# A change to a kernel

A Trainium2 kernel in Tile. Each change is traced through the code before it is run; then its result is given, and at the end why.

## The inputs

From the reference program:

~~~python
kernel_name = 'mk_conv_preact_d4_conv_nhwc192_e1f59c'
~~~

The reference program's inputs, by name, type and shape:

~~~text
x: float32 [8, 56, 56, 192]
L0_conv_p_w: float32 [576, 192]
L0_conv_p_b: float32 [576]
L0_conv_q_w: float32 [576, 192]
L0_conv_q_b: float32 [576]
L0_conv_v_w: float32 [576, 192]
L0_conv_v_b: float32 [576]
L0_conv_o_w: float32 [192, 576]
L0_conv_o_b: float32 [192]
L0_conv_slope: float32 [1, 576]
L0_conv_t1_w0: float32 [32, 1]
L0_conv_t1_b0: float32 [32]
L0_conv_t1_ws: float32 [3, 32, 32]
L0_conv_t1_bs: float32 [3, 32]
L0_conv_t1_wo: float32 [576, 32]
L0_conv_t1_bo: float32 [576]
L0_conv_t2_w0: float32 [32, 1]
L0_conv_t2_b0: float32 [32]
L0_conv_t2_ws: float32 [3, 32, 32]
L0_conv_t2_bs: float32 [3, 32]
L0_conv_t2_wo: float32 [576, 32]
L0_conv_t2_bo: float32 [576]
L1_conv_qkv_w: float32 [576, 192]
L1_conv_qkv_b: float32 [576]
L1_conv_proj_w: float32 [192, 192]
L1_conv_proj_b: float32 [192]
L1_conv_bias_table: float32 [169, 6]
L2_conv_w: float32 [3, 3, 1, 192]
L2_conv_b: float32 [192]
L3_conv_in_proj_w: float32 [768, 192]
L3_conv_conv_w: float32 [384, 1, 3, 3]
L3_conv_conv_b: float32 [384]
L3_conv_x_proj_w: float32 [4, 44, 384]
L3_conv_dt_w: float32 [4, 384, 12]
L3_conv_dt_b: float32 [4, 384]
L3_conv_A_logs: float32 [1536, 16]
L3_conv_Ds: float32 [1536]
L3_conv_ln_g: float32 [384]
L3_conv_ln_b: float32 [384]
L3_conv_out_proj_w: float32 [192, 384]
~~~

## The kernel

This version passes the check below. Parts that the changes do not touch are left out, as marked.

~~~python
from contextlib import ExitStack
import concourse.bass as bass
import concourse.tile as tile
from concourse import mybir
from concourse._compat import with_exitstack
F32 = mybir.dt.float32
AF = mybir.ActivationFunctionType
ALU = mybir.AluOpType
AX = mybir.AxisListType
PSUM = bass.MemoryType.PSUM
DRAM = bass.MemoryType.DRAM
H = W = 56
L = H * W
C = 192
CP = 96
D1 = 576
CH = 448
NCH = L // CH
TT = 112
WS, SHIFT, NH, HD = 7, 3, 6, 32
PT_ = WS * 2 * WS
DI, NS, R = 384, 16, 12
ND = DI // 128
NG = 2
NP = NS // NG
SLAB, SLAB_F = 10048, 2688
PACE = 0.95
@with_exitstack
def model(ctx: ExitStack, tc: tile.TileContext, a: dict, out: bass.AP):
    nc = tc.nc
    B = out.shape[0]
    const = ctx.enter_context(tc.tile_pool(name="const", bufs=1))
    dram = ctx.enter_context(tc.tile_pool(name="dram", bufs=1, space=DRAM))
    def load_const(pool, name, eng=None):
        t = pool.tile(list(a[name].shape), F32, name=name + "_sb")
        (eng or nc.sync).dma_start(out=t, in_=a[name])
        return t
    ident = load_const(const, "ident")
    gmat = load_const(const, "gmat")
    eps5 = const.tile([128, 1], F32, name="eps5")
    nc.vector.memset(eps5, 1e-5)
    stats0 = const.tile([CP, B, 2, 2], F32, name="stats0")
    ext = [dram.tile([D1, TT], F32, name=f"ext{i}") for i in range(2)]
    qv_d = [dram.tile([L, D1], F32, name=f"qv{b}") for b in range(B)]
    o_d = [[dram.tile([L, D1], F32, name=f"o{i}_{b}") for b in range(B)] for i in range(2)]
    x1_d, x2_d, x3_d = ([dram.tile([C, L], F32, name=f"x{i}_{b}") for b in range(B)] for i in (1, 2, 3))
    z_d = [dram.tile([128, ND, L], F32, name=f"z{b}") for b in range(B)]
    xc_d, bc_d = (
        [[dram.tile(shape, F32, name=f"{n}{o}_{b}") for b in range(B)] for o in range(2)]
        for n, shape in (("xc", [128, ND, L]), ("bc", [64, L]))
    )
    dl_d = [[dram.tile([128, ND, L], F32, name=f"dl{s}_{b}") for b in range(B)] for s in range(4)]
    bmask_d = dram.tile([PT_, 4, 6, PT_], F32, name="bmask_d")
    dg2_d = dram.tile([CP, 2, 9, CP], F32, name="dg2_d")
    dg3_d = dram.tile([128, ND, 9, 128], F32, name="dg3_d")
    def blocks(ap):
        return ap.rearrange("(k p) l -> p k l", p=CP)
    def group_stats(x, sp, ps, mean_out, rstd_out):
        st = sp.tile([CP, 2, NCH, 6], F32, name="gn_st")
        mv = sp.tile([CP, 2, 2], F32, name="gn_mv")
# ... lines 61 to 64 left out
        pm = ps.tile([128, 512], F32, name="ps_gn", tag="ps")
        nc.tensor.matmul(pm[:CP, 0:2], gmat, mv[:, :, 0], start=True, stop=True)
        nc.vector.tensor_copy(mean_out, pm[:CP, 0:2])
        dm = sp.tile([CP, 2], F32, name="gn_dm")
# ... lines 69 to 71 left out
        pv = ps.tile([128, 512], F32, name="ps_gn", tag="ps")
        nc.tensor.matmul(pv[:CP, 0:2], gmat, dm, start=True, stop=True)
        sd = sp.tile([CP, 2], F32, name="gn_sd")
        nc.scalar.activation(sd, pv[:CP, 0:2], AF.Sqrt, bias=eps5[:CP])
        nc.vector.reciprocal(rstd_out, sd)
    def normalize(dst, src, mean, rstd):
        nc.vector.tensor_scalar(dst, src, mean, rstd, ALU.subtract, ALU.mult)
    with tc.tile_pool(name="rpe", bufs=2) as rp, tc.tile_pool(name="rpe_ps", bufs=2, space=PSUM) as rps:
        pos = load_const(rp, "pos")
        slope = load_const(rp, "slope")
        nc.vector.tensor_scalar(slope, slope, 0.0, 1.0, ALU.max, ALU.min)
        nc.vector.tensor_scalar(slope, slope, 1.0 - 0.95, 0.95, ALU.mult, ALU.add)
        zeros = rp.tile([CP, W - 1], F32, name="zeros")
        nc.vector.memset(zeros, 0.0)
        decay = rp.tile([CP, 6, TT], F32, name="decay")
        nc.vector.memset(decay, 1.0)
        for c in range(6):
            nc.vector.tensor_tensor_scan(
# ... lines 90 to 93 left out
                ALU.mult,
                ALU.add,
            )
            nc.vector.tensor_copy(decay[:, c, 0 : W - 1], decay[:, c, 2 * W - 2 : W - 1 : -1])
        for i in range(2):
# ... lines 99 to 101 left out
            h = rp.tile([32, TT], F32, name="rpe_h")
            nc.vector.tensor_scalar(h, pos, w0, b0, ALU.mult, ALU.add)
            nc.vector.tensor_scalar_max(h, h, 0.0)
            for j in range(3):
                ph = rps.tile([128, 512], F32, name="ps_rpe")
                nc.tensor.matmul(ph[:32, :TT], ws[:, j, :], h, start=True, stop=True)
                h = rp.tile([32, TT], F32, name="rpe_h")
                nc.vector.tensor_scalar(h, ph[:32, :TT], bs[:, j : j + 1], 0.0, ALU.add, ALU.max)
            ea = rp.tile([CP, 6, TT], F32, name="rpe_ea")
            for c in range(6):
                pa = rps.tile([128, 512], F32, name="ps_rpe")
# ... lines 113 to 117 left out
    with (
        tc.tile_pool(name="qv_w", bufs=1) as wp,
        tc.tile_pool(name="qv", bufs=2) as sp,
        tc.tile_pool(name="qv_ps", bufs=2, space=PSUM) as ps,
        tc.tile_pool(name="qv_ps4", bufs=6, space=PSUM) as ps4,
    ):
        wqv = wp.tile([CP + 1, 2, 2 * D1], F32, name="wqv")
        nc.sync.dma_start(out=wqv[:CP, 0, :], in_=a["wqv"][0:CP])
        nc.sync.dma_start(out=wqv[:, 1, :], in_=a["wqv"][CP : 2 * CP + 1])
        for b in range(B):
            x = sp.tile([CP, 2, L], F32, name="x0")
            nc.sync.dma_start(out=x, in_=blocks(a["x"][b]))
            group_stats(x, sp, ps, stats0[:, b, :, 0], stats0[:, b, :, 1])
            xn = sp.tile([CP + 1, 2, L], F32, name="xn0")
# ... lines 132 to 134 left out
            for g in range(NCH):
                qv = sp.tile([TT, 4, D1], F32, name="qv")
                for t in range(4):
                    tok = slice((4 * g + t) * TT, (4 * g + t + 1) * TT)
                    sl = sp.tile([TT, 2 * D1], F32, name="sl", bufs=3)
                    for n in range(3):
                        pq = ps4.tile([TT, 384], F32, name="ps_qv")
# ... lines 142 to 149 left out
    NB = min(4, B)
    TC = 24
    G = NB * (H // 2)
    with (
        tc.tile_pool(name="tz", bufs=3) as sp,
        tc.tile_pool(name="tz_t", bufs=1) as tp,
        tc.tile_pool(name="tz_ps", bufs=8, space=PSUM) as ps,
    ):
        tm = [tp.tile([TT, TC, TT], F32, name=f"tm{i}") for i in range(3)]
# ... lines 159 to 161 left out
        for b0 in range(0, B, NB):
            for ax in range(2):
                def view(d, half, c0):
                    if ax == 0:
                        v = d.rearrange("(h w u) c -> u h w c", h=H, u=2)
                        return v[half, :, :, c0 : c0 + CP]
                    v = d.rearrange("(h u w) c -> u w h c", u=2, w=W)
                    return v[half, :, :, c0 : c0 + CP]
                for c0 in range(0, D1, CP):
                    x = sp.tile([TT, G, CP], F32, name="tzx")
# ... lines 172 to 177 left out
                    for c1 in range(0, CP, TC):
# ... lines 179 to 186 left out
                        for c2 in range(0, TC, 4):
                            po = ps.tile([TT, 4, G], F32, name="ps_tz")
                            for c in range(4):
                                nc.tensor.matmul(
                                    po[:, c, :], t[:, c2 + c, :], x[:, :, c1 + c2 + c], start=True, stop=True
                                )
                            cs = slice(c1 + c2, c1 + c2 + 4)
                            copy = nc.vector.tensor_copy if (c2 // 4) % 2 else nc.scalar.copy
                            copy(
                                x[:, :, cs].rearrange("p (b g) c -> p b g c", b=NB)[:, :, ::-1, :],
                                po.rearrange("p c (b g) -> p b g c", b=NB),
                            )
                    for b in range(NB):
                        for u in range(2):
                            nc.gpsimd.dma_start(
                                out=view(o_d[ax][b0 + b], 1 - u, c0),
                                in_=x[u * W : (u + 1) * W, b * 28 : (b + 1) * 28, :],
                            )
    with (
        tc.tile_pool(name="w", bufs=1) as wp,
        tc.tile_pool(name="sc", bufs=2) as sp,
        tc.tile_pool(name="bc", bufs=NP) as bcp,
        tc.tile_pool(name="ps_a", bufs=2, space=PSUM) as psa,
        tc.tile_pool(name="ps_y", bufs=1, space=PSUM) as psy,
        tc.tile_pool(name="ps", bufs=2, space=PSUM) as ps,
    ):
        p_b, o_b, qkv_b, pr_b = (load_const(wp, n) for n in ("p_b", "o_b", "qkv_b", "pr_b"))
        cb2, cb3, dt_b = (load_const(wp, n) for n in ("cb2", "cb3", "dt_b"))
        ln_g, ln_b, w_out, w_dt = (load_const(wp, n) for n in ("ln_g", "ln_b", "w_out", "w_dt"))
        negA = load_const(wp, "A_logs")
        nc.scalar.activation(negA, negA, AF.Exp)
        nc.vector.tensor_scalar_mul(negA, negA, -1.0)
        Dsum = wp.tile([128, ND], F32, name="Dsum")
        ones = wp.tile([128, 128], F32, name="ones")
        nc.vector.memset(ones, 1.0 / DI)
        zero2 = wp.tile([128, NG], F32, name="zero2")
        nc.vector.memset(zero2, 0.0)
        fold = wp.tile([128, 64], F32, name="fold")
        for r in (0, 64):
            nc.vector.tensor_copy(fold[r : r + 64, :], ident[r : r + 64, r : r + 64])
        ysum = wp.tile([128, ND, L], F32, name="ysum")
        slab = wp.tile([128, SLAB], F32, name="slab")
        slab_f = wp.tile([128, SLAB_F], F32, name="slab_f")
        def carve(base, parts, *shapes):
            views, at = [], 0
            for shape in shapes:
                n = 1
                for m in shape:
                    n *= m
                v = base[:parts, at : at + n]
                if len(shape) > 1:
                    names = [f"a{i}" for i in range(len(shape))]
                    v = v.rearrange(
                        f"p ({' '.join(names)}) -> p {' '.join(names)}", **dict(zip(names[1:], shape[1:]))
                    )
                views.append(v)
                at += n
            assert at <= base.shape[1], (at, base.shape)
            return views
        def bank():
            return ps.tile([128, 512], F32, name="ps_f")
        Ds = carve(slab, 128, (ND, 4))[0]
        nc.sync.dma_start(out=Ds, in_=a["Ds"])
        nc.vector.tensor_reduce(Dsum, Ds, axis=AX.X, op=ALU.add)
        bias, bmask, masks = carve(slab, PT_, (NH, WS, 2, WS), (4, 6, PT_), (4, PT_))
        nc.sync.dma_start(out=masks, in_=a["masks"])
        nc.gpsimd.memset(bias, 0.0)
        for i in range(WS):
            for u in range(2):
# ... lines 256 to 278 left out
        st = wp.tile([CP, 2, NCH, 6], F32, name="gn_st")
        mv = wp.tile([CP, 2, 2], F32, name="gn_mv")
        dm = wp.tile([CP, 2], F32, name="gn_dm")
        mr = wp.tile([CP, 2, 2], F32, name="gn_mr")
        nb = wp.tile([128, 8], F32, name="nb")
        vb = wp.tile([CP, 2], F32, name="vb")
        mxs = wp.tile([PT_, 2, 6], F32, name="mxs")
        def group_norm(n):
            for k in range(2):
                nc.vector.bn_aggr(out=mv[:, k, :], in_=st[:, k, :n].rearrange("p j s -> p (j s)"))
            p = bank()
            nc.tensor.matmul(p[:CP, 0:2], gmat, mv[:, :, 0], start=True, stop=True)
            yield 1, 0
            nc.vector.tensor_copy(mr[:, :, 0], p[:CP, 0:2])
# ... lines 293 to 296 left out
            p = bank()
            nc.tensor.matmul(p[:CP, 0:2], gmat, dm, start=True, stop=True)
            yield 1, 0
            nc.scalar.activation(mr[:, :, 1], p[:CP, 0:2], AF.Ln, bias=eps5[:CP])
            nc.scalar.activation(mr[:, :, 1], mr[:, :, 1], AF.Exp, scale=-0.5)
            yield 0, 0
        def absorb(w, stats, bias_in, bias_out, rows, cols, c0=0):
# ... lines 304 to 316 left out
            yield 1, 0
            if bias_in is None:
                nc.scalar.activation(bias_out, p[:rows, :cols], AF.Copy, scale=-1.0)
            else:
                nc.vector.tensor_sub(bias_out, bias_in, p[:rows, :cols])
            yield 0, 0
        def gate(b):
# ... lines 324 to 327 left out
            def load_x(j):
                nc.sync.dma_start(out=x[:, j % 2], in_=blocks(a["x"][b])[:, :, j * CH : (j + 1) * CH])
            def load_ot(n):
                j, c = divmod(n, 3)
                for i in range(2):
                    nc.sync.dma_start(
                        out=ot[:, n % 2, i],
                        in_=o_d[i][b][j * CH : (j + 1) * CH, c * C : (c + 1) * C].rearrange(
                            "(t p) c -> p t c", p=TT
                        ),
                    )
# ... lines 339 to 342 left out
            for j in range(NCH):
# ... lines 344 to 346 left out
                for c in range(6):
                    yield 0, 1
                    p = bank()
                    for k in range(2):
                        nc.tensor.matmul(
                            p[:CP, :CH], w_p[:, k, c * CP : (c + 1) * CP], x[:, j % 2, k, :], start=k == 0, stop=k == 1
                        )
                    yield 1, 0
                    nc.scalar.activation(s[:, c, :], p[:CP, :CH], AF.Identity, bias=nb[:CP, c : c + 1])
                nc.scalar.activation(s, s, AF.Silu)
                for c in range(6):
                    n = 3 * j + c // 2
                    if c % 2 == 0 and n + 1 < 3 * NCH:
                        load_ot(n + 1)
                    yield 0, 1
                    p = bank()
                    for t in range(4):
                        for i in range(2):
                            nc.tensor.matmul(
                                p[:CP, t * TT : (t + 1) * TT],
# ... lines 367 to 373 left out
                for m in range(2):
# ... lines 375 to 381 left out
                    xm = x[:, j % 2, m, :]
                    nc.vector.scalar_tensor_tensor(xm, p[:CP, :CH], o_b[:, m : m + 1], xm, ALU.add, ALU.add)
                    nc.vector.bn_stats(out=st[:, m, j, :], in_=xm)
                nc.sync.dma_start(out=blocks(x1_d[b])[:, :, tok], in_=x[:, j % 2])
            yield 0, 0
            yield from group_norm(NCH)
        def attention(b):
# ... lines 389 to 408 left out
            def rows(wh):
                r0 = wh * WS + SHIFT
                return [(0, WS, r0)] if r0 + WS <= H else [(0, H - r0, r0), (H - r0, WS, 0)]
            def image(d, k, i0, i1, h0):
                return d[k * CP : (k + 1) * CP, h0 * W : (h0 + i1 - i0) * W].rearrange("p (h w) -> p h w", w=W)
            def load_x(wh):
                for i0, i1, h0 in rows(wh):
                    for k in range(2):
                        nc.sync.dma_start(out=xs[:, wh % 2, k, i0:i1, :W], in_=image(x1_d[b], k, i0, i1, h0))
            load_x(0)
            yield 0, 0
# ... lines 420 to 433 left out
            for wh in range(H // WS):
# ... lines 435 to 458 left out
                for q in range(4):
                    kind = 2 * (wh == 7) + (q == 3)
                    def scores(p, hh, t):
                        row = slice(hh * HD, (hh + 1) * HD)
                        nc.tensor.matmul(
                            p[:PT_, t * PT_ : (t + 1) * PT_], qk[row, t, q, :], qk[row, 2 + t, q, :], start=True, stop=True
                        )
                    def biased(p, hh):
                        nc.vector.scalar_tensor_tensor(
                            S[:, 2 * hh : 2 * hh + 2, :],
                            p[:PT_, : 2 * PT_].rearrange("p (t m) -> p t m", t=2),
                            HD**-0.5,
                            bmask[:, kind, 2 * hh : 2 * hh + 2, :],
                            ALU.mult,
                            ALU.add,
                        )
                    yield 0, 2
# ... lines 476 to 485 left out
                        scores(p, 2, t)
                    pv = p[:PT_, 2 * PT_ : 2 * PT_ + C]
                    for k in range(2):
                        nc.tensor.matmul(pv, xw[:, k, q, :], w_qkv[:, k, 2 * C :], start=k == 0, stop=k == 1)
                    yield 1, 0
                    nc.scalar.copy(v, pv)
                    biased(p, 2)
                    mx, sm = mxs[:, 0], mxs[:, 1]
                    nc.vector.tensor_reduce(mx, S, axis=AX.X, op=ALU.max, negate=True)
                    yield 0, 0
                    for e in range(6):
                        nc.scalar.activation(
                            S[:, e, :], S[:, e, :], AF.Exp, bias=mx[:, e : e + 1], accum_out=sm[:, e : e + 1]
                        )
                    nc.vector.reciprocal(sm, sm)
                    yield 0, 0
                    for e in range(6):
                        nc.scalar.activation(S[:, e, :], S[:, e, :], AF.Copy, scale=sm[:, e : e + 1])
                    for g in range(2):
                        yield 0, 1
                        p = bank()
                        for e in range(3):
                            nc.tensor.transpose(
                                p[:PT_, e * PT_ : (e + 1) * PT_], S[:, 3 * g + e, :], ident[:PT_, :PT_]
                            )
                        yield 1, 0
                        nc.scalar.copy(
                            ST[:, 3 * g : 3 * g + 3, :].rearrange("p a m -> p (a m)"), p[:PT_, : 3 * PT_]
# ... lines 514 to 516 left out
                    for t in range(2):
                        for hh in range(3):
                            h = 3 * t + hh
                            nc.tensor.matmul(
                                p[hh * HD : (hh + 1) * HD, t * PT_ : (t + 1) * PT_],
                                v[:, h * HD : (h + 1) * HD],
                                ST[:, 2 * hh + t, :],
                                start=True,
                                stop=True,
                            )
                    yield 1, 0
                    nc.scalar.copy(oT[:, :, q, :], p[:CP, : 2 * PT_].rearrange("p (t m) -> p t m", t=2))
                for m in range(2):
# ... lines 530 to 541 left out
                    for cd, cs in ((slice(0, W - SHIFT), slice(SHIFT, W)), (slice(W - SHIFT, W), slice(0, SHIFT))):
                        nc.vector.scalar_tensor_tensor(
                            x[:, m, :, cs], pi[:, :, cd], vb[:, m : m + 1], x[:, m, :, cs], ALU.add, ALU.add
                        )
                for i0, i1, h0 in rows(wh):
                    for k in range(2):
                        nc.sync.dma_start(out=image(x2_d[b], k, i0, i1, h0), in_=x[:, k, i0:i1, :W])
            yield 0, 0
        def conv2(b):
            dg, xh, xp, xo = carve(slab, CP, (2, 9, CP), (2, 2, 10, W), (2, 2, 10, W + 2), (2, 2, CH))
            nc.sync.dma_start(out=dg, in_=dg2_d)
            def span(j):
                return max(8 * j - 1, 0), min(8 * j + 9, H)
            def load_x(j):
                r0, r1 = span(j)
                at = r0 - (8 * j - 1)
                for k in range(2):
                    nc.sync.dma_start(
                        out=xh[:, j % 2, k, at : at + r1 - r0, :],
                        in_=x2_d[b][k * CP : (k + 1) * CP, r0 * W : r1 * W].rearrange("p (h w) -> p h w", w=W),
                    )
# ... lines 563 to 573 left out
            for j in range(NCH):
# ... lines 575 to 577 left out
                if j + 1 < NCH:
                    load_x(j + 1)
                else:
                    nc.scalar.activation(xp[:, u, :, 9, :], ident[:CP, : 2 * W + 4].rearrange("p (k w) -> p k w", k=2), AF.Copy, scale=0.0)
                for k in range(2):
# ... lines 583 to 590 left out
                for k in range(2):
# ... lines 592 to 604 left out
                    nc.vector.scalar_tensor_tensor(
# ... lines 606 to 608 left out
                        xh[:, u, k, 1:9, :].rearrange("p h w -> p (h w)"),
                        ALU.add,
                        ALU.add,
                    )
                    nc.vector.bn_stats(out=st[:, k, j, :], in_=xo[:, u, k, :])
# ... lines 614 to 616 left out
        def inner(b):
# ... lines 618 to 620 left out
            for d in range(ND):
# ... lines 622 to 624 left out
                def load_x(j):
                    nc.sync.dma_start(out=x[:, j % 2], in_=blocks(x3_d[b])[:, :, j * CH : (j + 1) * CH])
# ... lines 627 to 631 left out
                for j in range(NCH):
                    if j + 1 < NCH:
                        load_x(j + 1)
                    for u in range(2):
# ... lines 636 to 642 left out
                        if u:
                            nc.scalar.activation(zt[:, j % 2, :], p[:, :CH], AF.Identity, bias=nb[:, 1:2])
                            nc.sync.dma_start(out=z_d[b][:, d, j * CH : (j + 1) * CH], in_=zt[:, j % 2, :])
                        else:
                            nc.scalar.activation(
                                xp[:, 8 * j + 1 : 8 * j + 9, 1 : W + 1],
# ... lines 649 to 662 left out
                            xp[:, 8 * j + dy : 8 * j + dy + 8, dx : dx + W],
                            start=t == 0,
                            stop=t == 8,
                        )
                        if t in (4, 8):
                            yield 1, 0
                    nc.scalar.activation(
                        xc[:, j * CH : (j + 1) * CH], p[:, :CH], AF.Identity, bias=cb3[:, d : d + 1]
                    )
                yield 0, 0
                nc.scalar.activation(xc, xc, AF.Silu)
                nc.sync.dma_start(out=xc_d[0][b][:, d, :], in_=xc)
                xT = xp.rearrange("p h w -> p (h w)")[:, :L]
                for j in range(NCH):
                    if j % 2 == 0:
                        yield 0, 0
                    nc.scalar.copy(
                        xT.rearrange("p (w h) -> p h w", h=H)[:, 8 * j : 8 * j + 8, :],
                        xc[:, j * CH : (j + 1) * CH].rearrange("p (h w) -> p h w", w=W),
                    )
                nc.sync.dma_start(out=xc_d[1][b][:, d, :], in_=xT)
                yield 0, 0
        def steps(b):
            w_x, xc, rc, dl = carve(slab, 128, (2, ND, 128), (2, ND, CH), (2, CH), (2, ND, CH))
            nc.sync.dma_start(out=w_x, in_=a["w_x"])
            todo = [(o, j) for o in range(2) for j in range(NCH)]
            def load_x(n):
                o, j = todo[n]
                nc.sync.dma_start(out=xc[:, n % 2], in_=xc_d[o][b][:, :, j * CH : (j + 1) * CH])
            load_x(0)
            yield 0, 0
            for n, (o, j) in enumerate(todo):
                tok = slice(j * CH, (j + 1) * CH)
                if n + 1 < len(todo):
                    load_x(n + 1)
                yield 0, 1
# ... lines 699 to 704 left out
                for d in range(ND):
                    yield 0, 2
                    held = []
                    for s in range(2):
                        row = slice(32 * s, 32 * s + R)
                        held.append(bank())
                        nc.tensor.matmul(
                            held[s][:, :CH], w_dt[row, o, d * 128 : (d + 1) * 128], rc[row, n % 2, :], start=True, stop=True
                        )
                    yield 2, 0
                    for s in range(2):
                        nc.scalar.activation(
                            dl[:, s, d, :], held[s][:, :CH], AF.Identity, bias=dt_b[:, 2 * o + s, d : d + 1]
                        )
                for s in range(2):
                    nc.scalar.activation(dl[:, s], dl[:, s], AF.Softplus)
                    nc.sync.dma_start(out=dl_d[2 * o + s][b][:, :, tok], in_=dl[:, s])
            yield 0, 0
        def front(b):
            yield from gate(b)
            yield from attention(b)
            yield from conv2(b)
            yield from inner(b)
            yield from steps(b)
        def finish(b, j):
            yc, sq, rs, x3 = carve(slab_f, 128, (ND, CH), (ND, CH // 2), (CH // 2,), (2, CH // 2))
            x3 = x3[:CP]
            n = CH // 2
            def mean(p, src, n):
                for d in range(ND):
                    nc.tensor.matmul(p[:, :n], ones, src[:, d, :], start=d == 0, stop=d == ND - 1)
            y = ysum[:, :, j * CH : (j + 1) * CH]
            yield 0, 1
            p = bank()
            mean(p, y, CH)
            yield 1, 0
            nc.vector.tensor_sub(yc, y, p[:, :CH].unsqueeze(1).to_broadcast([128, ND, CH]))
            for u in range(2):
                tok = slice(j * CH + u * n, j * CH + (u + 1) * n)
                yu = yc[:, :, u * n : (u + 1) * n]
                nc.scalar.activation(sq, yu, AF.Square)
                yield 0, 1
                p = bank()
                mean(p, sq, n)
                yield 1, 0
                nc.scalar.activation(rs, p[:, :n], AF.Ln, bias=eps5)
                nc.scalar.activation(rs, rs, AF.Exp, scale=-0.5)
                nc.sync.dma_start(out=sq, in_=z_d[b][:, :, tok])
                nc.sync.dma_start(out=x3, in_=blocks(x3_d[b])[:, :, tok])
                yield 0, 0
                nc.gpsimd.tensor_mul(yu, yu, rs.unsqueeze(1).to_broadcast([128, ND, n]))
                yield 0, 0
                nc.scalar.activation(sq, sq, AF.Silu)
                for d in range(ND):
                    nc.scalar.activation(
                        yu[:, d, :], yu[:, d, :], AF.Identity, scale=ln_g[:, d : d + 1], bias=ln_b[:, d : d + 1]
                    )
                yield 0, 0
                nc.gpsimd.tensor_mul(yu, yu, sq)
                yield 0, 1
                p = bank()
                for m in range(2):
                    for d in range(ND):
                        nc.tensor.matmul(
                            p[:CP, m * n : (m + 1) * n],
                            w_out[:, d, m * CP : (m + 1) * CP],
                            yu[:, d, :],
                            start=d == 0,
                            stop=d == ND - 1,
                        )
                    yield 1, 0
                nc.vector.tensor_add(x3, x3, p[:CP, :CH].rearrange("p (m n) -> p m n", m=2))
                nc.sync.dma_start(out=blocks(out[b])[:, :, tok], in_=x3)
            yield 0, 0
        def scan_view(t, slot, j):
            if slot < 2:
                return t[:, j * CH : (j + 1) * CH].rearrange("p (u v) -> p u v", v=H)
            return t.rearrange("p (h w) -> p w h", w=W)[:, 8 * j : 8 * j + 8, :]
        chunks = [
            (b, slot, j)
            for b in range(B)
            for slot in range(4)
            for j in (range(NCH - 1, -1, -1) if slot % 2 else range(NCH))
        ]
        pairs = [(i, d, k) for i in range(len(chunks)) for d in range(ND) for k in range(NP)]
        bms, cms, deltas, dus, xcs, states, hss, das, hcs, yps, ysb = ({} for _ in range(11))
        def load_bc(i, k):
            b, slot, j = chunks[i]
            for ts, name, r0 in ((bms, "bm", 0), (cms, "cm", NS)):
                ts[i, k] = bcp.tile([128, NG, CH], F32, name=name)
                r = slot % 2 * 32 + r0 + NG * k
                src = bc_d[slot // 2][b][r : r + NG, j * CH : (j + 1) * CH]
                nc.sync.dma_start(out=ts[i, k], in_=src.unsqueeze(0).to_broadcast([128, NG, CH]))
        def load_xc(i, d):
            b, slot, j = chunks[i]
            t = sp.tile([128, CH], F32, name="xcd", bufs=4)
            nc.sync.dma_start(out=t, in_=xc_d[slot // 2][b][:, d, j * CH : (j + 1) * CH])
            return t
        def load_delta(i):
            b, slot, j = chunks[i]
            delta = deltas[i] = sp.tile([128, ND, CH + 2], F32, name="delta")
            nc.gpsimd.memset(delta[:, :, 0 : CH + 2 : CH + 1], 1e30)
            nc.sync.dma_start(out=delta[:, :, 1 : CH + 1], in_=dl_d[slot][b][:, :, j * CH : (j + 1) * CH])
        def times_x(i, d):
            du = dus[i, d] = sp.tile([128, 1, CH], F32, name="du", bufs=4)
            nc.gpsimd.tensor_mul(du[:, 0, :], deltas[i][:, d, 1 : CH + 1], xcs.pop((i, d)))
        def tokens(i):
            return (slice(0, CH), CH, 0) if chunks[i][1] % 2 else (slice(1, CH + 1), 0, CH)
        def on_pool(d, k):
            return (d * NP + k) * 5 % 12 < 5
        def inject(g):
            i, d, k = pairs[g]
            hs = hss[g] = sp.tile([128, NG, CH + 1], F32, name="hs", bufs=5)
            nc.gpsimd.tensor_mul(hs[:, :, tokens(i)[0]], dus[i, d].to_broadcast([128, NG, CH]), bms[i, k])
        def initial(g):
            i, d, k = pairs[g]
            src = zero2 if i % NCH == 0 else states[i - 1][:, d, NG * k : NG * k + NG]
            nc.scalar.copy(hss[g][:, :, tokens(i)[1]], src)
        def decay(g):
            i, d, k = pairs[g]
            slot = chunks[i][1]
            dA = psa.tile([128, 1024], F32, name="ps_a")
            dA = das[g] = dA[:, : NG * (CH + 1)].rearrange("p (n t) -> p n t", n=NG)
            at = slot % 2
            for n in range(NG):
                c = NG * k + n
                nc.scalar.activation(
                    dA[:, n, :], deltas[i][:, d, at : at + CH + 1], AF.Exp, scale=negA[:, slot, d, c : c + 1]
                )
        def scan(g):
            i, d, k = pairs[g]
            step = slice(None, None, -1) if chunks[i][1] % 2 else slice(None)
            dA, hs = (t.rearrange("p n t -> p (n t)")[:, step] for t in (das[g], hss[g]))
            h = hs if on_pool(d, k) else dA
            nc.vector.tensor_tensor_scan(h, dA, hs, 0.0, ALU.mult, ALU.add)
        def times_c(g, eng):
            i, d, k = pairs[g]
            h = hss[g] if on_pool(d, k) else das[g]
            hc = hcs[g] = sp.tile([128, NG, CH], F32, name="hc", tag="hc", bufs=4)
            eng.tensor_mul(hc, h[:, :, tokens(i)[0]], cms[i, k])
        def keep_state(g):
            i, d, k = pairs[g]
            if i not in states:
                states[i] = sp.tile([128, ND, NS], F32, name="state")
            h = hss[g] if on_pool(d, k) else das[g]
            nc.scalar.copy(states[i][:, d, NG * k : NG * k + NG], h[:, :, tokens(i)[2]])
        def add_up(g):
            i, d, k = pairs[g]
            if k == 0:
                yps[i, d] = psy.tile([128, 2, 512], F32, name="ps_y")
            for r in range(2):
                row = slice(64 * r, 64 * r + 64)
                for n in range(NG):
                    nc.tensor.matmul(
                        yps[i, d][64 * n : 64 * n + 64, r, :CH],
                        ident[row, row],
                        hcs[g][row, n, :],
                        start=k == 0,
                        stop=k == NP - 1,
                    )
        def sums(i, d):
            b, slot, j = chunks[i]
            sb = sp.tile([128, 2, CH], F32, name="ysb", tag="hc", bufs=4)
            nc.scalar.copy(sb, yps[i, d][:, :, :CH])
            x = load_xc(i, d) if slot == 0 else None
            yield 0, 1
            pf = bank()
            for r in range(2):
                nc.tensor.matmul(pf[64 * r : 64 * r + 64, :CH], fold, sb[:, r, :], start=True, stop=True)
            yield 1, 0
            tok = slice(j * CH, (j + 1) * CH)
            if slot == 0:
                nc.vector.scalar_tensor_tensor(
                    ysum[:, d, tok], x, Dsum[:, d : d + 1], pf[:, :CH], ALU.mult, ALU.add
                )
            else:
                yv = scan_view(ysum[:, d], slot, j)
                nc.vector.tensor_add(yv, yv, pf[:, :CH].rearrange("p (u v) -> p u v", v=H))
            yield 0, 0
        class Parts:
            def __init__(self):
                self.clients = []
            def add(self, work, first=True):
                entry = [work, 0, 0]
                self.clients.insert(0 if first else len(self.clients), entry)
                return entry
            def resume(self, entry):
                got = next(entry[0], None)
                if got is None:
                    self.clients.remove(entry)
                else:
                    entry[1:] = got
            def step(self, n):
                for entry in list(self.clients):
                    if entry[1]:
                        self.resume(entry)
                for entry in list(self.clients):
                    for _ in range(n if entry is self.clients[-1] else 1):
                        if not entry[1] and entry[2] + sum(e[1] for e in self.clients) <= 2:
                            self.resume(entry)
                            if entry not in self.clients:
                                break
        def drain(work):
            for _ in work:
                pass
        drain(front(0))
        with tc.manual_schedule():
            for k in range(NP):
                load_bc(0, k)
            load_delta(0)
            for d in range(ND):
                xcs[0, d] = load_xc(0, d)
                times_x(0, d)
            ahead, last = 3, len(pairs) - 1
            for g in range(ahead):
                inject(g)
            initial(0), initial(1)
            decay(0)
            parts = Parts()
            due = 0.0
            fronts = {}
            for g, (i, d, k) in enumerate(pairs):
                b, slot, j = chunks[i]
                if i % (4 * NCH) == 0 and d == 0 and k == 0 and b + 1 < B:
                    fronts[b + 1] = parts.add(front(b + 1), first=False)
                more = i + 1 < len(chunks)
                if more and d == 1:
                    if k == 0:
                        if i + 1 in range(4 * NCH, len(chunks), 4 * NCH):
                            n = 0
                            while fronts[b + 1] in parts.clients:
                                parts.step(1)
                                n += 1
                            print("front of image", b + 1, "left over:", n)
                        load_delta(i + 1)
                        for e in range(ND):
                            xcs[i + 1, e] = load_xc(i + 1, e)
                    if k in (3, 4, 5):
                        times_x(i + 1, k - 3)
                pi, pd, pk = pairs[g - 1]
                if g + ahead <= last:
                    inject(g + ahead)
                if g and on_pool(pd, pk):
                    times_c(g - 1, nc.gpsimd)
                if g:
                    keep_state(g - 1)
                if g < last:
                    decay(g + 1)
                if g + 2 <= last:
                    initial(g + 2)
                scan(g)
                if not on_pool(d, k):
                    times_c(g, nc.vector)
                if g and pd == ND - 1 and pi + 1 < len(chunks):
                    load_bc(pi + 1, pk)
                if g >= 2:
                    add_up(g - 2)
                if k == 2 and g > NP:
                    parts.add(sums(*((i, d - 1) if d else (i - 1, ND - 1))))
                if slot == 0 and b > 0 and d == 0 and k == 5:
                    parts.add(finish(b - 1, j))
                due += PACE
                parts.step(int(due))
                due -= int(due)
            if on_pool(d, k):
                times_c(last, nc.gpsimd)
            for g in (last - 1, last):
                add_up(g)
            drain(sums(i, d))
            for j in range(NCH):
                drain(finish(B - 1, j))
def constants():
    import numpy as np
# ... lines 978 to 986 left out
    for last_row in range(2):
        for last_pair in range(2):
# ... lines 989 to 991 left out
            m = np.where(region[:, None] != region[None, :], f(-100.0), f(0.0))
            masks[:, 2 * last_row + last_pair, :] = np.where(window[:, None] != window[None, :], f(-1e30), m)
    return {"ident": np.eye(128, dtype=f), "gmat": gmat, "pos": pos, "masks": masks}
def layouts(i):
    import numpy as np
    def parts(v, p=CP):
        v = np.asarray(v)
        return v.reshape((-1, p) + v.shape[1:]).swapaxes(0, 1)
    def with_bias(w, b):
        return np.concatenate([np.asarray(w).T, np.asarray(b)[None]], axis=0)
    a = {"x": np.asarray(i["x"]).transpose(0, 3, 1, 2).reshape(-1, C, L)}
    p = "L0_conv_"
    a["wqv"] = np.concatenate(
        [with_bias(i[p + "q_w"], i[p + "q_b"]), with_bias(i[p + "v_w"], i[p + "v_b"])], axis=1
    )
    a["w_p"], a["p_b"] = parts(np.asarray(i[p + "p_w"]).T), parts(i[p + "p_b"])
    a["w_o"], a["o_b"] = parts(np.asarray(i[p + "o_w"]).T), parts(i[p + "o_b"])
    a["slope"] = parts(np.asarray(i[p + "slope"])[0])
    for n, t in enumerate(("t1_", "t2_")):
        a[f"t{n}_w0"] = i[p + t + "w0"]
# ... lines 1012 to 1014 left out
        a[f"t{n}_wo"] = np.asarray(i[p + t + "wo"]).T
        a[f"t{n}_bo"] = parts(i[p + t + "bo"])
    p = "L1_conv_"
    a["w_qkv"], a["qkv_b"] = parts(np.asarray(i[p + "qkv_w"]).T), parts(i[p + "qkv_b"])
    a["w_pr"], a["pr_b"] = parts(np.asarray(i[p + "proj_w"]).T), parts(i[p + "proj_b"])
    table = np.asarray(i[p + "bias_table"])[::-1].T.reshape(2, 3, 2 * WS - 1, 2 * WS - 1)
    a["table"] = table.swapaxes(0, 1).reshape(NH, 2 * WS - 1, 2 * WS - 1)
    p = "L2_conv_"
    a["cw2"], a["cb2"] = parts(np.asarray(i[p + "w"]).reshape(9, C).T), parts(i[p + "b"])
    p = "L3_conv_"
    a["w_in"] = parts(np.asarray(i[p + "in_proj_w"]).T)
    a["cw3"] = parts(np.asarray(i[p + "conv_w"]).reshape(DI, 9), 128)
    a["cb3"] = parts(i[p + "conv_b"], 128)
    order = [0, 2, 1, 3]
    xw, dw = np.asarray(i[p + "x_proj_w"]), np.asarray(i[p + "dt_w"])
    w_x = np.zeros((DI, 2, 128), np.float32)
    w_dt = np.zeros((128, 2, DI), np.float32)
    for s, k in enumerate(order):
# ... lines 1033 to 1035 left out
        w_dt[32 * r : 32 * r + R, o] = dw[k].T
    a["w_x"], a["w_dt"] = parts(w_x, 128).transpose(0, 2, 1, 3), w_dt
    a["dt_b"] = np.asarray(i[p + "dt_b"])[order].reshape(4, ND, 128).transpose(2, 0, 1)
    a["A_logs"] = np.asarray(i[p + "A_logs"]).reshape(4, ND, 128, NS)[order].transpose(2, 0, 1, 3)
    a["Ds"] = np.asarray(i[p + "Ds"]).reshape(4, ND, 128).transpose(2, 1, 0)
    a["ln_g"], a["ln_b"] = parts(i[p + "ln_g"], 128), parts(i[p + "ln_b"], 128)
    a["w_out"] = parts(np.asarray(i[p + "out_proj_w"]).T, 128)
    a.update(constants())
    return {k: np.ascontiguousarray(v) for k, v in a.items()}
def kernel(**inputs):
# ... lines 1046 to 1050 left out
    aps = {
        k: nc.dram_tensor(f"in_{k}_dram", v.shape, mybir.dt.from_np(v.dtype), kind="ExternalInput").ap()
        for k, v in arrays.items()
    }
    out = nc.dram_tensor("out_dram", arrays["x"].shape, F32, kind="ExternalOutput").ap()
# ... lines 1056 to 1061 left out
~~~

## The check

Each version is built for the chip and then run in the instruction-level simulator with its race detector on. The run must end, and the outputs must be finite and agree with the reference within bounds. A version can fail by a data race, a semaphore race, a deadlock, NaN or inf, wrong values, a read of memory that it has not written, or a refusal by the build. The simulator fills memory that was never written with NaN and refuses most reads of bytes that still belong to an earlier tile. Tile gives a tile its slot at its first write; tiles of one tag take their slots in the order in which the code first writes them, while other ready work may be reordered; a deadlock over slots is found when the kernel is built.

## Change 1, to the kernel above

~~~diff
--- before.py
+++ after.py
@@ -24,7 +24,7 @@
 NG = 2
 NP = NS // NG
 SLAB, SLAB_F = 10048, 2688
-PACE = 0.95
+PACE = 1.2
 @with_exitstack
 def model(ctx: ExitStack, tc: tile.TileContext, a: dict, out: bass.AP):
     nc = tc.nc
@@ -243,6 +243,8 @@
                 at += n
             assert at <= base.shape[1], (at, base.shape)
             return views
+        def usual_functions():
+            nc.scalar.preload_act_table_set("natural_log_exp_and_others")
         def bank():
             return ps.tile([128, 512], F32, name="ps_f")
         Ds = carve(slab, 128, (ND, 4))[0]
@@ -353,7 +355,9 @@
                         )
                     yield 1, 0
                     nc.scalar.activation(s[:, c, :], p[:CP, :CH], AF.Identity, bias=nb[:CP, c : c + 1])
+                yield 0, 0, 5.0
                 nc.scalar.activation(s, s, AF.Silu)
+                usual_functions()
                 for c in range(6):
                     n = 3 * j + c // 2
                     if c % 2 == 0 and n + 1 < 3 * NCH:
@@ -492,15 +496,19 @@
                     biased(p, 2)
                     mx, sm = mxs[:, 0], mxs[:, 1]
                     nc.vector.tensor_reduce(mx, S, axis=AX.X, op=ALU.max, negate=True)
-                    yield 0, 0
+                    yield 0, 0, 0.9
                     for e in range(6):
                         nc.scalar.activation(
                             S[:, e, :], S[:, e, :], AF.Exp, bias=mx[:, e : e + 1], accum_out=sm[:, e : e + 1]
                         )
+                        if e == 2:
+                            yield 0, 0, 0.9
                     nc.vector.reciprocal(sm, sm)
-                    yield 0, 0
+                    yield 0, 0, 0.9
                     for e in range(6):
                         nc.scalar.activation(S[:, e, :], S[:, e, :], AF.Copy, scale=sm[:, e : e + 1])
+                        if e == 2:
+                            yield 0, 0, 0.9
                     for g in range(2):
                         yield 0, 1
                         p = bank()
@@ -669,8 +677,9 @@
                     nc.scalar.activation(
                         xc[:, j * CH : (j + 1) * CH], p[:, :CH], AF.Identity, bias=cb3[:, d : d + 1]
                     )
-                yield 0, 0
+                yield 0, 0, 5.5
                 nc.scalar.activation(xc, xc, AF.Silu)
+                usual_functions()
                 nc.sync.dma_start(out=xc_d[0][b][:, d, :], in_=xc)
                 xT = xp.rearrange("p h w -> p (h w)")[:, :L]
                 for j in range(NCH):
@@ -716,8 +725,10 @@
                         nc.scalar.activation(
                             dl[:, s, d, :], held[s][:, :CH], AF.Identity, bias=dt_b[:, 2 * o + s, d : d + 1]
                         )
+                yield 0, 0, 5.2
+                nc.scalar.activation(dl, dl, AF.Softplus)
+                usual_functions()
                 for s in range(2):
-                    nc.scalar.activation(dl[:, s], dl[:, s], AF.Softplus)
                     nc.sync.dma_start(out=dl_d[2 * o + s][b][:, :, tok], in_=dl[:, s])
             yield 0, 0
         def front(b):
@@ -753,8 +764,10 @@
                 nc.sync.dma_start(out=x3, in_=blocks(x3_d[b])[:, :, tok])
                 yield 0, 0
                 nc.gpsimd.tensor_mul(yu, yu, rs.unsqueeze(1).to_broadcast([128, ND, n]))
-                yield 0, 0
+                yield 0, 0, 3.3
                 nc.scalar.activation(sq, sq, AF.Silu)
+                usual_functions()
+                yield 0, 0, 1.4
                 for d in range(ND):
                     nc.scalar.activation(
                         yu[:, d, :], yu[:, d, :], AF.Identity, scale=ln_g[:, d : d + 1], bias=ln_b[:, d : d + 1]
@@ -788,6 +801,9 @@
         ]
         pairs = [(i, d, k) for i in range(len(chunks)) for d in range(ND) for k in range(NP)]
         bms, cms, deltas, dus, xcs, states, hss, das, hcs, yps, ysb = ({} for _ in range(11))
+        delta2 = wp.tile([128, 2, ND, CH + 2], F32, name="delta2")
+        for u in range(2):
+            nc.gpsimd.memset(delta2[:, u, :, 0 : CH + 2 : CH + 1], 1e30)
         def load_bc(i, k):
             b, slot, j = chunks[i]
             for ts, name, r0 in ((bms, "bm", 0), (cms, "cm", NS)):
@@ -802,8 +818,7 @@
             return t
         def load_delta(i):
             b, slot, j = chunks[i]
-            delta = deltas[i] = sp.tile([128, ND, CH + 2], F32, name="delta")
-            nc.gpsimd.memset(delta[:, :, 0 : CH + 2 : CH + 1], 1e30)
+            delta = deltas[i] = delta2[:, i % 2]
             nc.sync.dma_start(out=delta[:, :, 1 : CH + 1], in_=dl_d[slot][b][:, :, j * CH : (j + 1) * CH])
         def times_x(i, d):
             du = dus[i, d] = sp.tile([128, 1, CH], F32, name="du", bufs=4)
@@ -811,7 +826,7 @@
         def tokens(i):
             return (slice(0, CH), CH, 0) if chunks[i][1] % 2 else (slice(1, CH + 1), 0, CH)
         def on_pool(d, k):
-            return (d * NP + k) * 5 % 12 < 5
+            return (d * NP + k) * 3 % 8 < 3
         def inject(g):
             i, d, k = pairs[g]
             hs = hss[g] = sp.tile([128, NG, CH + 1], F32, name="hs", bufs=5)
@@ -883,27 +898,33 @@
             yield 0, 0
         class Parts:
             def __init__(self):
-                self.clients = []
-            def add(self, work, first=True):
-                entry = [work, 0, 0]
+                self.clients, self.now, self.time = [], [], 0.0
+            def add(self, work, first=True, now=False):
+                entry = [work, 0, 0, 0.0]
+                if now:
+                    self.now.append(work)
                 self.clients.insert(0 if first else len(self.clients), entry)
                 return entry
             def resume(self, entry):
+                self.time -= entry[3]
                 got = next(entry[0], None)
                 if got is None:
                     self.clients.remove(entry)
-                else:
-                    entry[1:] = got
-            def step(self, n):
-                for entry in list(self.clients):
-                    if entry[1]:
+                    return
+                entry[1:3] = got[:2]
+                entry[3] = got[2] if len(got) > 2 else 0.5 if got[0] else 0.1
+            def step(self, time):
+                self.time = min(self.time + time, 2.0)
+                old = [e for e in self.clients if e[1]]
+                for entry in old + [e for e in self.clients if e not in old]:
+                    while (self.time > 0 or entry[0] in self.now) and entry in self.clients:
+                        if entry[1] and entry not in old:
+                            break
+                        if entry in old:
+                            old.remove(entry)
+                        if entry[2] + sum(e[1] for e in self.clients if e is not entry) > 2:
+                            break
                         self.resume(entry)
-                for entry in list(self.clients):
-                    for _ in range(n if entry is self.clients[-1] else 1):
-                        if not entry[1] and entry[2] + sum(e[1] for e in self.clients) <= 2:
-                            self.resume(entry)
-                            if entry not in self.clients:
-                                break
         def drain(work):
             for _ in work:
                 pass
@@ -921,7 +942,6 @@
             initial(0), initial(1)
             decay(0)
             parts = Parts()
-            due = 0.0
             fronts = {}
             for g, (i, d, k) in enumerate(pairs):
                 b, slot, j = chunks[i]
@@ -931,16 +951,13 @@
                 if more and d == 1:
                     if k == 0:
                         if i + 1 in range(4 * NCH, len(chunks), 4 * NCH):
-                            n = 0
                             while fronts[b + 1] in parts.clients:
-                                parts.step(1)
-                                n += 1
-                            print("front of image", b + 1, "left over:", n)
+                                parts.step(9)
                         load_delta(i + 1)
                         for e in range(ND):
                             xcs[i + 1, e] = load_xc(i + 1, e)
-                    if k in (3, 4, 5):
-                        times_x(i + 1, k - 3)
+                    if k in (5, 6, 7):
+                        times_x(i + 1, k - 5)
                 pi, pd, pk = pairs[g - 1]
                 if g + ahead <= last:
                     inject(g + ahead)
@@ -957,15 +974,13 @@
                     times_c(g, nc.vector)
                 if g and pd == ND - 1 and pi + 1 < len(chunks):
                     load_bc(pi + 1, pk)
+                if k == 2 and g > NP:
+                    parts.add(sums(*((i, d - 1) if d else (i - 1, ND - 1))), now=True)
+                if slot == 0 and b > 0 and d == 0 and k == 5:
+                    parts.add(finish(b - 1, j))
+                parts.step(PACE * (0.4 if on_pool(d, k) else 1.4))
                 if g >= 2:
                     add_up(g - 2)
-                if k == 2 and g > NP:
-                    parts.add(sums(*((i, d - 1) if d else (i - 1, ND - 1))))
-                if slot == 0 and b > 0 and d == 0 and k == 5:
-                    parts.add(finish(b - 1, j))
-                due += PACE
-                parts.step(int(due))
-                due -= int(due)
             if on_pool(d, k):
                 times_c(last, nc.gpsimd)
             for g in (last - 1, last):
~~~

### Trace

1. Hunks in order.
 - `PACE` goes from 0.95 to 1.2.
 - `usual_functions` wraps `nc.scalar.preload_act_table_set`. It is called after Silu in gate, inner and finish, and after Softplus in steps.
 - Many yields get a third element, a cost.
 - The two per-`s` Softplus calls in steps become one over `dl`.
 - `delta2`, [128, 2, ND, 450] in `wp`, replaces the `delta` tile of `sp`, with its 1e30 edges set once.
 - `on_pool` becomes `*3 % 8 < 3`.
 - `Parts` runs on a time budget, with `now` clients.
 - `times_x` moves to k 5, 6, 7.
 - `sums`, `finish` and `step` now precede `add_up(g - 2)`.

2. Space. The old `delta` was 3*450*4 = 5400 bytes in two slots, 10800 in all. `delta2` is 2*5400 = 10800 bytes. Memory moves between pools and does not grow. PSUM stays at 2*2 + 2 + 2 = 8 banks.

3. `delta2` contents. The memset slice `0 : CH + 2 : CH + 1` names columns 0 and 449, and the DMA writes `1 : CH + 1`, columns 1 to 448. Every column `decay` reads (0..448 or 1..449) therefore has a writer, and the DMA never covers the edges. Can chunk i+1 overwrite data still needed? `load_delta(i + 1)` at d=1, k=0 writes half (i+1)%2, last used by chunk i-1. The last `decay` of i-1 is issued one pair before chunk i starts, and its `times_x` earlier still, so the overlap is an ordinary tracked write-after-read.

4. Softplus. `dl` is a contiguous [128, 2, 3, 448] carve of `slab`. All six Identity activations per step are issued before the merged call, and both stores follow it. The values are the same as with two calls.

5. The table preload names `"natural_log_exp_and_others"`, a set that the Trainium skill's ScalarE page lists as holding both exp and ln. That page also says a load is placed before each activation that needs one, so the hint moves no tensor data. Whether the builder accepts this method name is not visible; nothing printed contradicts it.

6. `du` with four slots. At (i, d=1, k=5), `inject(g + ahead)` of the previous iteration already covered (i,1,7), so du(i,1) is finished. Live are du(i,2) and three new ones: four. First use of du(i+1,0) is `inject` of (i+1,0,0), issued at (i,2,5), after all three. `xcd` holds three loads from k=0 plus one `sums` x at k=2: four again, and the three are consumed at k 5 to 7, before the next `sums` at d=2, k=2.

7. `on_pool`. 8*3 is a multiple of 8, so d drops out; k*3 mod 8 gives 0,3,6,1,4,7,2,5, so the pool takes k = 0, 3, 6. All four users (`scan`, `times_c`, `keep_state` and the loop) call the same function. The last pair has k=7, so its `times_c` runs on VectorE inside the loop. `dA` slots: `keep_state(g - 1)` still precedes `decay(g + 1)`.

8. `yps`, one slot. At k=1, `add_up(g - 2)` issues k=7 of the previous d. At k=2, `sums` is added with `now=True`, and its first resume has need 0. The bank test is 0 + others > 2, which is false while at most two are held. So `nc.scalar.copy(sb, yps...)` is emitted in that step whatever the time, ahead of `add_up(g - 2)` with its new tile. That closes it.

9. Bank count. A client with need n resumes only when n plus the others' held is at most 2. An old holder is resumed once, then breaks if it holds again (`entry[1] and entry not in old`). Its own holding is excluded from the sum, but it asks anew only after its release has been emitted, as in `finish` (`tensor_sub`, Square, then `yield 0, 1`). Two live banks at most among clients that ask first; `group_norm` takes its first bank with need 0, so there the test alone does not exclude a third.

10. The `hc` tag, four slots. Write order around k=2 is hc[7 of previous d], hc0, hc1, hc2, sb. sb needs hc[7], whose `add_up` went out at k=1. hc3, hc4, hc5 reuse hc0, hc1, hc2, drained at k = 2, 3, 4. hc6 can take sb's slot, or hc3's, drained at k=5, if sb is still held. The next sb comes behind the next d's hc0, hc1, hc2 and then needs sb's slot, so the fold matmuls must precede `add_up` of the next d's k=0 on TensorE, at its k=2. Can `sums` starve that long? Old holders go first and may retake banks: `steps` takes two for d = 0, 1, 2. Then `yield 0, 0, 5.2` is reached with nothing held, and the cap of 2.0 makes time negative once it is paid. `sums` then proceeds regardless of time. That is about three steps, k=4 or 5, inside the limit. With `finish` and a one-bank front, the costs 3.3 and 1.4 free a bank similarly.

11. `ysum` across images. `finish(b - 1, j)` is added at d=0, k=5 and must issue `tensor_sub(yc, y, ...)` before `sums(i, 0)`, added at d=1, k=2, writes the same columns. Credits are 1.68, or 0.48 at k = 0, 3, 6. If the front paid a 5.0 Silu at k=4, time exceeds -5.0; k=5, 6, 7, 0, 1 add 6.0, so `finish` takes its bank by k=1. At k=2 it is old and goes before the new `sums`. If the front, still holding, pays at k=5, time after k=4 was about -0.1 or more, so 1.58 - 0.5 - 5.0 = -3.92; k=6, 7, 0, 1 add 4.32, giving 0.4 at k=1, again in time. At k=2 `finish` as an old client issues the subtraction first. The margin is thin but positive for gate. Inner's 5.5 paid at k=5 would give -4.42 and miss, so where does inner fall? Slot 0 grants 168 * 1.23, about 207, of which seven `finish` take about 97. Gate needs roughly 95 and attention follows, so inner lies in a later slot, where no `finish` is added.

12. `slab_f` is shared by successive `finish` calls. One costs about 14; 24 pairs give about 29.5, and `sums` uses under 2. The front gets only one turn ahead of it when holding, so the previous call ends before the next starts.

13. Termination. `while fronts[b + 1] in parts.clients: parts.step(9)` lifts time to a positive value each trip, since deficits stay above -7, and old holders release. The front advances and ends. `min(..., 2.0)` cannot hold it back.

14. Weighing. No certain fault was found. The riskiest new access is the read of `y` in `finish` against the `sums` write to `ysum`; credits of 4.32 against a debt of 3.92, with old clients first, close it. What remains uncertain is the preload call and the estimated schedule through omitted lines. The forecast is that the version passes.

Verdict before the run: it passes the check (chance of passing: 75 in 100).

### Result

The version passed the check. It also gave the right result on a Trainium2 chip.

## Why change 1 passed

A near version deadlocked:

~~~text
DeadlockException: Deadlock detected!
Tile ps_y_12218 (needed by I-12219, InstMatmult from kernel.py::873) is waiting for a slot of tag 'ps_y' (without tag= or offset=, a tile's tag is its name) of pool 'ps_y' (bufs=1); all of that tag's slots are held by ps_y_12077.
Tile hc_12245 (needed by I-12246, InstTensorTensor from kernel.py::859) is waiting for a slot of tag 'hc' (without tag= or offset=, a tile's tag is its name) of pool 'sc' (bufs=4); all of that tag's slots are held by hc_12194, hc_12202, hc_12216, hc_12237.
[cut]
~~~

From that version to this one:

~~~diff
--- before.py
+++ after.py
@@ -25,5 +25,5 @@
 NP = NS // NG
 SLAB, SLAB_F = 10048, 2688
-PACE = 1.0
+PACE = 1.2
 @with_exitstack
 def model(ctx: ExitStack, tc: tile.TileContext, a: dict, out: bass.AP):
@@ -899,7 +899,9 @@
         class Parts:
             def __init__(self):
-                self.clients, self.time = [], 0.0
-            def add(self, work, first=True):
+                self.clients, self.now, self.time = [], [], 0.0
+            def add(self, work, first=True, now=False):
                 entry = [work, 0, 0, 0.0]
+                if now:
+                    self.now.append(work)
                 self.clients.insert(0 if first else len(self.clients), entry)
                 return entry
@@ -911,10 +913,10 @@
                     return
                 entry[1:3] = got[:2]
-                entry[3] = got[2] if len(got) > 2 else 0.6 if got[0] else 0.3
+                entry[3] = got[2] if len(got) > 2 else 0.5 if got[0] else 0.1
             def step(self, time):
                 self.time = min(self.time + time, 2.0)
                 old = [e for e in self.clients if e[1]]
                 for entry in old + [e for e in self.clients if e not in old]:
-                    while self.time > 0 and entry in self.clients:
+                    while (self.time > 0 or entry[0] in self.now) and entry in self.clients:
                         if entry[1] and entry not in old:
                             break
@@ -950,9 +952,6 @@
                     if k == 0:
                         if i + 1 in range(4 * NCH, len(chunks), 4 * NCH):
-                            n = 0
                             while fronts[b + 1] in parts.clients:
                                 parts.step(9)
-                                n += 1
-                            print("front of image", b + 1, "left over:", n, g)
                         load_delta(i + 1)
                         for e in range(ND):
@@ -977,5 +976,5 @@
                     load_bc(pi + 1, pk)
                 if k == 2 and g > NP:
-                    parts.add(sums(*((i, d - 1) if d else (i - 1, ND - 1))))
+                    parts.add(sums(*((i, d - 1) if d else (i - 1, ND - 1))), now=True)
                 if slot == 0 and b > 0 and d == 0 and k == 5:
                     parts.add(finish(b - 1, j))
~~~

The easiest place to break is the hand-over of the single `ps_y` slot. At k == 2, `add_up(g - 2)` handles k == 0 of the new d and takes a new `ps_y` tile. The old tile is freed only by `nc.scalar.copy(sb, yps[i, d][:, :, :CH])` in `sums`. Issued too late, the copy can lock, because `sb` also takes a slot of tag `hc`, and those slots fill with tiles whose readers wait for the new `ps_y` tile. The kernel before the change issues it in `parts.step` after `add_up(g - 2)` and passes, so issuing it first is safe but not strictly required.

The near version resumed clients only under `while self.time > 0`, so a costly front step could leave `sums` waiting past `add_up` and past the next `hc` tiles. The message fits: `ps_y_12218`, needed by matmul I-12219, waits for `ps_y_12077`. `hc_12245`, needed by I-12246, waits for four held `hc` tiles, likely those of k = 0 to 3. Their readers are the blocked matmul and those behind it, and the late copy comes after them in tag order. Which client had spent the time is not shown.

Here `parts.add(sums(...), now=True)` with `or entry[0] in self.now` runs the first resume at any credit. The repair also raises `PACE` and lowers the two default costs, which gives more credit but does not guarantee it. That resume needs no bank, and `parts.step` stands before `add_up(g - 2)`. The deciding rule, that tiles of one tag are first written in code order, is stated with the check; the single `ps_y` slot and the four `hc` slots come from the code and the message.

The trace in hindsight. The forecast was right. Step 8 decided it: `now=True` puts the copy ahead of the new tile, and step 10 rightly finds that `sb` reuses the slot of the previous d's k = 7.

Step 3, "one pair before chunk i starts": `decay(g + 1)` issues the last decay at (i-1, 2, 6), two pairs before (i, 0, 0); its conclusion holds.

Step 12, "`sums` uses under 2": each costs 0.1 + 0.5 + 0.1 = 0.7, so three per chunk cost 2.1; 29.52 still covers them and one `finish` of 13.9.

Steps 10 and 11 estimate schedules partly through left-out lines of steps, gate and inner. The result settles the preload name, the `ysum` order and the bank budget for the schedule that was run.

To carry over. When a time budget decides when helper work is issued in a manual schedule, check that the work freeing a one-slot tile is issued before that tag's next first write even when the credit is negative. Check also any second tag, such as `hc`, whose slot that work itself needs.
